# A change to a kernel

A Trainium2 kernel in raw Bass. Each change is traced through the code before it is run; then its result is given, and at the end why.

## The inputs

From the reference program:

~~~python
kernel_name = 'mk_decoder_postln_d1_seqx_r8_88cdb5'
~~~

The reference program's inputs, by name, type and shape:

~~~text
x: float32 [8, 256, 128]
ctx_1024: float32 [8, 512, 128]
L0_attn_ln_gamma: float32 [128]
L0_attn_ln_beta: float32 [128]
L0_attn_w_qkv: float32 [128, 3072]
L0_attn_w_out: float32 [1024, 128]
L0_attn_log_temp: float32 [1]
L0_xattn_Wq: float32 [128, 128]
L0_xattn_bq: float32 [128]
L0_xattn_Wk: float32 [128, 128]
L0_xattn_bk: float32 [128]
L0_xattn_Wv: float32 [128, 128]
L0_xattn_bv: float32 [128]
L0_xattn_ln_gamma: float32 [128]
L0_xattn_ln_beta: float32 [128]
L0_ffn_W1: float32 [512, 128]
L0_ffn_b1: float32 [512]
L0_ffn_W2: float32 [128, 512]
L0_ffn_b2: float32 [128]
~~~

## The kernel

This version passes the check below. Parts that the changes do not touch are left out, as marked.

~~~python
from contextlib import ExitStack
import numpy as np
import concourse.bass as bass
from concourse import mybir
F32, BF16 = mybir.dt.float32, mybir.dt.bfloat16
I16, U16, I32 = mybir.dt.int16, mybir.dt.uint16, mybir.dt.int32
ALU = mybir.AluOpType
ACT = mybir.ActivationFunctionType
AX = mybir.AxisListType
P = 128
B, N, D = 8, 256, 128
S = 512
HEADS, DH = 16, 64
INNER = HEADS * DH
TOK = B * N
TILES = TOK // P
OFFSET = 129.0
GROUPS = HEADS // 4
UNIT = 1024
BANK = 512
HID = 512
HC = HID // P
XHEADS = 16
XDH = D // XHEADS
EPS = 1e-5
TINY = 1e-8
STAGES = 4
KB = 512
FLOOR = -0.5 + 2.0 ** -16
GROW = float(np.nextafter(np.float32(127.25 / 127), np.float32(0)))
FINE = 2.0 ** 14
def head_of(g, pos):
    return 4 * g + 2 * (pos % 2) + pos // 2
def decoder_layer(nc, x, ctx_in, at_g, at_b, w_qkv, w_out, log_temp, x_wq, x_bq, x_wk, x_bk, x_wv,
# ... lines 35 to 37 left out
    with ctx:
        ctx.enter_context(nc.allow_non_contiguous_dma(reason="small vectors"))
        mem = ctx.enter_context(nc.sbuf_tensor("mem", [P, 200 * KB], BF16))
        def at(kb, shape, dt):
            n = int(np.prod(shape)) * (2 if dt in (F32, I32) else 1)
            start = int(kb * KB)
            v = mem[:, start:start + n]
            if dt != BF16:
                v = v.bitcast(dt)
            if len(shape) > 1:
                names = "abcd"[:len(shape)]
                v = v.rearrange(f"p ({' '.join(names)}) -> p {' '.join(names)}",
                                **{c: s for c, s in zip(names[1:], shape[1:])})
            return v
        def sb(name, shape, dt=F32):
            return ctx.enter_context(nc.sbuf_tensor(name, shape, dt))
        ps = ctx.enter_context(nc.psum_tensor("ps", [P, 8, BANK], F32))
        def sem(name):
            if name not in sems:
                sems[name] = ctx.enter_context(nc.semaphore(name))
            return sems[name]
# ... lines 59 to 96 left out
        e_ring = at(160, [4, 4, N], F32)
        y_ring = at(176, [4, 4, N], I16)
        fine_ring = at(184, [2, 2, UNIT], I16)
# ... lines 100 to 113 left out
        o_cv = o_codes.rearrange("p (bb e) h j n -> p bb e h (j n)", e=2)[:, :, :, 2]
        t_b = t_fine.bitcast(I16).rearrange("p (bb h) g j n -> p bb h g j n", h=2)
        def o_pair(bb, u):
            return o_fv[:, bb, u // 2, (u % 2) * UNIT:(u % 2 + 1) * UNIT]
# ... lines 118 to 121 left out
        b2_b = at(145, [1, D], F32)
        p_i = at(146, [TILES, D], I16)
        xr = at(0, [TILES, D], F32)
        x1 = at(8, [TILES, D], F32)
        x1T = at(16, [TOK], F32)
        t1 = at(24, [TILES, D], F32)
        t2 = at(32, [TILES, D], F32)
        x2 = at(40, [TILES, D], F32)
        x2_i = at(48, [TILES, D], I16)
        x2_c = at(52, [TILES, D], BF16)
        x2T = at(56, [TOK], BF16)
        hid = at(60, [HC, TOK], F32)
        hid_i = at(92, [HC, TOK], I16)
        hid_c = at(108, [HC, TOK], BF16)
        x1b = at(160, [TILES, D], F32)
        x2b = at(168, [TILES, D], F32)
        t3 = at(176, [TILES, D], F32)
        y_out = at(32, [TILES, D], F32)
        ident = sb("ident", [P, P])
        ones = sb("ones", [P, P])
        ident_b = sb("ident_b", [P, P], BF16)
        ones_b = sb("ones_b", [3, P], BF16)
        w1T = sb("w1T", [P, HID], BF16)
        w2T = sb("w2T", [P, HC, D], BF16)
        fold1 = sb("fold1", [P, 8, P], I16)
        fold2 = fold1[:, :, 0:DH]
        diag = fold1[:].bitcast(F32).rearrange("p (k x) n -> p k (x n)", x=2)
        run_o = fold1[:].bitcast(BF16).rearrange("p (o x) n -> p o (x n)", o=1)
        r_run = sb("r_run", [P, 2, 4])
        fine_c = sb("fine_c", [P, 4])
        row_inv = sb("row_inv", [P, 4, 4])
        r_now = sb("r_now", [P, 4, 4])
        row_max = sb("row_max", [P, 2, 8])
        neg_max = sb("neg_max", [P, 4, 4])
        row_sum = sb("row_sum", [P, 4, 4])
        stats = at(199, [TILES, 6], F32)
        mv = at(199.5, [TILES, 2], F32)
        sd = sb("sd", [P, TILES])
        rsd = sb("rsd", [P, TILES])
        newton = at(199.75, [TILES], F32)
        var_eps = at(199.875, [TILES], F32)
        nmr = at(199.875, [TILES], F32)
        d_max = sb("d_max", [P, 24])
        c = sb("c", [P, 64])
        cb = sb("cb", [P, 16], BF16)
        ci = sb("ci", [P, 4], I32)
        cs_col = sb("cs_col", [P, B])
        gbc = sb("gbc", [P, 2])
        gb_i = sb("gb_i", [P, 2], I16)
        xbv_col = sb("xbv_col", [P, B])
        xbv_rest = sb("xbv_rest", [P, B])
        xbv_bf = sb("xbv_bf", [P, 3, B], BF16)
# ... lines 174 to 177 left out
        lt = sb("lt", [P, 1])
        k_i = sb("k_i", [P, 1], I16)
        m6, x6 = sb("m6", [P, 6]), sb("x6", [P, 6])
        s4, i4 = sb("s4", [P, 4]), sb("i4", [P, 4])
# ... lines 182 to 185 left out
        def col(name):
            names.setdefault(name, len(names))
            assert len(names) <= 64
            return c[:, names[name]:names[name] + 1]
        block = ctx.enter_context(nc.Block())
        QKV_UNITS = 12
        QKV_MAX_DVE = (3, 7, 11)
        QKV_CODE_DVE = (2, 5, 8, 11)
        DOT_UNITS = 8
        DOT_MAX_DVE = (3, 7)
        QKV_MAX_RING = 4
        QKV_RING = 3
        DOT_RING = 4
        def rank(u, mine):
            return sum(1 for k in range(u + 1) if k in mine)
        def split(n, dve):
            return [u for u in range(n) if u not in dve], list(dve)
        @block.sync
        def _(sp):
# ... lines 205 to 211 left out
            t_g = t_fine.rearrange("p b g j n -> p (b g) j n")
            def stage_group(phase, grp, slot):
                sp.wait_ge(sem(f"dots_{phase}_unit"), 2 * grp + 2)
                sp.dma_start(stage[:, slot], qk_g[:, grp]).then_inc(sem(f"staged_{phase}{slot}"), 16)
            n_act, n_dve = QKV_UNITS - len(QKV_CODE_DVE), len(QKV_CODE_DVE)
            for s in range(STAGES):
# ... lines 218 to 220 left out
            with sp.Fori(0, B * GROUPS // STAGES - 1) as it:
                for s in range(STAGES):
                    stage_group("max", it * STAGES + s + STAGES, s)
            def transpose_group(grp, slot):
                sp.wait_ge(sem("fine"), 2 * grp + 6)
                sp.dma_start_transpose(
                    t_g[:, grp], fine_ring[:, slot].rearrange("p c n -> p (c n)").bitcast(BF16),
                ).then_inc(sem(f"transposed{slot}"), 16)
            sp.wait_ge(sem("xm_whole"), 1)
            sp.dma_start(m_dram, xm).then_inc(sem("xm_saved"), 16)
            sp.wait_ge(sem("dots_max_unit"), B * DOT_UNITS + 2 * STAGES)
            for s in range(STAGES):
                stage_group("codes", s, s)
# ... lines 234 to 241 left out
            def stage_v(b, h):
                sp.wait_ge(sem("av_group"), b * 4 + 12)
                sp.dma_start(v_stage[:, h], v_b[:, b]).then_inc(sem(f"v_staged{h}"), 16)
            for s in range(2):
                transpose_group(B * GROUPS - STAGES + s, s % 2)
            sp.wait_ge(sem("dots_codes_unit"), B * DOT_UNITS + 2 * STAGES)
            sp.dma_start(w_out_again, w_out.rearrange("(j p) d -> p j d", p=P)).then_inc(sem("w_out_again"), 16)
            sp.wait_ge(sem("exp_done"), B * DOT_UNITS + 4)
            stage_v(0, 0)
            for s in range(2, STAGES):
                transpose_group(B * GROUPS - STAGES + s, s % 2)
            sp.wait_ge(sem("transposed0"), 16 + 16 * B * GROUPS // 2)
            stage_v(1, 1)
            with sp.Fori(0, B // 2 - 1) as bb:
# ... lines 256 to 272 left out
        def _(pool):
            pl = nc.gpsimd
            count = [0]
            def link(ins):
                ins.then_inc(sem("pool_chain"), 1)
                count[0] += 1
                pool.wait_ge(sem("pool_chain"), count[0])
            pl.memset(ones[:], 1.0)
            pl.memset(ones_b[:], 1.0)
# ... lines 282 to 299 left out
            eye = ident[0:B, 0:B].rearrange("p (b o) -> p b o", o=1).to_broadcast((B, B, D))
            pool.wait_ge(sem("bkv_loaded"), 32)
            pl.tensor_tensor(bk_sel, bkv[:, 0:1].to_broadcast((B, B, D)), eye, ALU.mult)
            pl.tensor_tensor(bv_sel, bkv[:, 1:2].to_broadcast((B, B, D)), eye, ALU.mult)
            pool.wait_ge(sem("ctx_loaded"), 16)
            ctx_v = ctx_sb.rearrange("p (b k) d -> p b k d", k=4)
            link(pl.tensor_tensor(ctx_sum, ctx_v[:, :, 0], ctx_v[:, :, 1], ALU.add))
            link(pl.tensor_tensor(ctx_sum, ctx_sum, ctx_v[:, :, 2], ALU.add))
            pl.tensor_tensor(ctx_sum, ctx_sum, ctx_v[:, :, 3], ALU.add).then_inc(sem("ctx_sum"), 1)
            pool.wait_ge(sem("lt_loaded"), 16)
            link(pl.tensor_scalar(col("lt"), lt[:], 88.0, -80.0, ALU.min, ALU.max))
            link(pl.tensor_scalar(k_i[:], col("lt"), float(np.log2(np.e)), 0.0, ALU.mult, ALU.add))
# ... lines 312 to 320 left out
                link(pl.tensor_tensor(col("p"), col("p"), col("r"), ALU.mult))
                link(pl.tensor_scalar(col("p"), col("p"), 1.0, 1.0 / f, ALU.mult, ALU.add))
            link(pl.tensor_scalar(k_i[:], col("k"), 128.0, 127.0 * 128, ALU.mult, ALU.add))
            link(pl.tensor_scalar(col("2k"), k_i[:].bitcast(BF16), 1.0, 0.0, ALU.mult, ALU.add))
            pl.tensor_tensor(col("temp_raw"), col("p"), col("2k"), ALU.mult).then_inc(sem("temp_raw"), 1)
            pool.wait_ge(sem("qkv_scale"), 1)
            pl.memset(run_max, 0.0).then_inc(sem("run_max_zero"), 1)
            pool.wait_ge(sem("xm_ready"), 1)
            pl.tensor_tensor(xm, xm, ident[:].rearrange("p (o d) -> p o d", o=1).to_broadcast((P, B, D)),
                             ALU.add).then_inc(sem("xm_whole"), 1)
            pool.wait_ge(sem("xbv_ready"), 1)
            rest = xbv_col
            for k in range(3):
                link(pl.tensor_scalar(xbv_bf[:, k], rest[:], 1.0, 0.0, ALU.mult, ALU.add))
                ins = pl.tensor_scalar(xbv_parts[:, k], xbv_bf[:, k], 1.0, 0.0, ALU.mult, ALU.add)
                if k < 2:
                    link(ins)
                    link(pl.tensor_tensor(xbv_rest[:], rest[:], xbv_parts[:, k], ALU.subtract))
                    rest = xbv_rest
            ins.then_inc(sem("xbv_parts"), 1)
            pool.sem_inc(sem("fine"), 4)
            pool.sem_inc(sem("r_fine"), 4)
            with pool.Fori(0, B) as b:
                for u in range(DOT_UNITS):
                    unit = b * DOT_UNITS + u
                    pool.wait_ge(sem("row_inv"), unit + 5)
                    pl.tensor_tensor(r_now[:, u % 4], row_inv[:, u % 4], fine_c[:], ALU.mult)\
                        .then_inc(sem("r_fine"), 1)
                    pool.wait_ge(sem("r_fine"), unit + 5)
                    if u % 2 == 0:
                        pool.wait_ge(sem(f"transposed{(u // 2) % 2}"), (b * 2 + u // 4 + 1) * 16)
                    pool.sem_inc(sem("fine_begun"), 1)
                    for pos in range(4):
                        ins = pl.tensor_scalar(fine_ring[:, (u // 2) % 2, u % 2, pos * N:(pos + 1) * N],
                                               e_ring[:, u % 4, pos], r_now[:, u % 4, pos:pos + 1], FLOOR,
                                               ALU.mult, ALU.add)
                    ins.then_inc(sem("fine"), 1)
            v_pairs = v_codes.rearrange("p (b c) n -> p b c n", c=2)
            pool.wait_ge(sem("cast_v"), GROUPS * len(QKV_CODE_DVE))
            pool.wait_ge(sem("cast_a"), GROUPS * (QKV_UNITS - len(QKV_CODE_DVE)) + 4)
            with pool.Fori(0, B // 2) as bb:
                for h in range(2):
                    pool.wait_ge(sem("av_group"), bb * 8 + 4 * h + 12)
                    pl.tensor_tensor(v_sum[:, h], v_pairs[:, bb * 2 + h, 0], v_pairs[:, bb * 2 + h, 1], ALU.add)\
                        .then_inc(sem("v_sum"), 1)
            for bb in range(B // 2):
                pool.wait_ge(sem("o_i_act"), bb + 1)
                pl.tensor_scalar(o_cv[:, bb, 1], o_iv[:, bb, 1], 1.0, 0.0, ALU.mult, ALU.add)\
                    .then_inc(sem("o_codes_odd"), 1)
            def x1_beta(q):
                pool.wait_ge(sem("x1_part"), q + 1)
                pl.tensor_tensor(x1b[:, 4 * q:4 * q + 4], x1[:, 4 * q:4 * q + 4],
                                 gb_x[:, 1:2].to_broadcast((P, 4, D)), ALU.add).then_inc(sem("x1b_ready"), 1)
            def gamma_n2(q):
                pool.wait_ge(sem("n2_ready"), q + 1)
                pl.tensor_tensor(t1[:, 4 * q:4 * q + 4], t2[:, 4 * q:4 * q + 4],
                                 gb_x[:, 0:1].to_broadcast((P, 4, D)), ALU.mult).then_inc(sem("n2_scaled"), 1)
            def x2_b2(q):
                pool.wait_ge(sem("x2_ready"), q + 1)
                pl.tensor_tensor(x2b[:, 4 * q:4 * q + 4], x2[:, 4 * q:4 * q + 4],
                                 b2_b.to_broadcast((P, 4, D)), ALU.add).then_inc(sem("x2b_ready"), 1)
            pool.wait_ge(sem("rows_again"), 48)
            for step, q in (
                    (x1_beta, 0), (x1_beta, 1), (x1_beta, 2), (x1_beta, 3), (gamma_n2, 0), (gamma_n2, 1),
                    (gamma_n2, 2), (x2_b2, 0), (x2_b2, 1), (gamma_n2, 3), (x2_b2, 2), (x2_b2, 3)):
                step(q)
            pool.wait_ge(sem("hid_inv"), 1)
            pl.tensor_scalar(hid_i[:, 2], hid[:, 2], col("inv"), 0.0, ALU.mult, ALU.add)\
                .then_inc(sem("hid_i_pool"), 1)
        @block.tensor
        def _(pe):
            te = nc.tensor
            def mm(o_, l_, r_, start=True, stop=True):
                return te.matmul(o_, l_, r_, start=start, stop=stop)
            n_across = [0]
            def across(bank, src, n):
                n_across[0] += 1
                pe.wait_ge(sem("diagonals"), n_across[0])
                for k in range(0, n, 4):
                    m = min(4, n - k)
                    last = mm(ps[:, bank + k // 4, 0:m * P],
                              ones[:], src[:, k:k + m].rearrange("p k n -> p (k n)"))
                last.then_inc(sem("across"), 1)
# ... lines 404 to 438 left out
            mm(ps[0:B, 4, 0:D], cs_col[:], xw_T[:, 1], True, False)
            mm(ps[0:B, 4, 0:D], s512[:], bkv[0:1, 1], False, True).then_inc(sem("r2_ps"), 1)
            w5 = w_codes.rearrange("p (s g j c) -> p s g j c", s=3, g=GROUPS, j=2)
            w_v = w_codes[:, 2 * INNER:3 * INNER]
            hT_t = hT_codes.rearrange("p (g k n) -> p g k n", g=GROUPS, k=4)
            def qkv_unit(gi, u, slot):
                for k in range(2):
                    if u < 8:
                        jj, kind, half = u // 4, (u // 2) % 2, u % 2
                        tok = half * UNIT + k * BANK
                        last = mm(ps[:, 2 * slot + k, :], w5[:, kind, gi, jj], hT_codes[:, tok:tok + BANK])
                    else:
                        last = mm(ps[:, 2 * slot + k, :], hT_t[:, gi, u - 8], w_v[:, k * BANK:(k + 1) * BANK])
                return last
            def free_slot(i, u, n, ring, dve, act_sem, dve_sem):
                acts, dves = split(n, dve)
                old = u - ring
                back = 1 if old < 0 else 0
                old %= n
                if old in dves:
                    pe.wait_ge(sem(dve_sem), (i + 1 - back) * len(dves) + rank(old, dves))
                else:
                    pe.wait_ge(sem(act_sem), (i + 1 - back) * len(acts) + rank(old, acts))
            pe.wait_ge(sem("a1_ready"), 1)
            pe.wait_ge(sem("r2_ready"), 1)
# ... lines 464 to 502 left out
            last.then_inc(sem("mlp_T_ps"), 1)
            def dots_unit(u, slot):
                cq, st = u % 2, stage[:, u // 2]
                for pos in (0, 2, 1, 3):
                    part = slice(DH * (pos // 2), DH * (pos // 2) + DH)
                    last = mm(ps[:, 2 * slot + pos // 2, (pos % 2) * N:(pos % 2 + 1) * N],
                              st[part, pos % 2, cq * P:(cq + 1) * P], st[part, 2 + pos % 2, :])
                return last
# ... lines 511 to 522 left out
            pe.sem_inc(sem("dots_codes_unit"), 2 * STAGES)
            pe.sem_inc(sem("av_group"), 16)
            pe.sem_inc(sem("y_ready_u"), 3)
            across(7, diag, 1)
            with pe.Fori(0, B) as b:
                for u in range(DOT_UNITS):
                    if u % 2 == 0:
                        pe.wait_ge(sem(f"staged_codes{u // 2}"), b * 16 + 16)
                    pe.wait_ge(sem("y_ready_u"), b * DOT_UNITS + u + 1)
                    dots_unit(u, u % DOT_RING).then_inc(sem("dots_codes_unit"), 1)
            across(0, diag, 1)
            pe.wait_ge(sem("attn_scale"), 1)
            with pe.Fori(0, B // 2) as bb:
                for h in range(2):
                    pe.wait_ge(sem("v_sum"), bb * 2 + h + 1)
                    pe.wait_ge(sem(f"v_staged{h}"), bb * 16 + 16)
                    for g in range(GROUPS):
                        slot = 2 * h + g // 2
                        if g % 2 == 0:
                            pe.wait_ge(sem("o_read"), bb * 4 + slot + 1)
                        pe.wait_ge(sem("t_codes"), bb * 8 + 4 * h + g + 1)
                        tc_ = t_codes[:, g].rearrange("p (c o m) n -> p c o m n", c=2, o=4)
# ... lines 545 to 558 left out
            for b in range(B):
                pe.wait_ge(sem("o_codes_odd" if b % 2 else "o_codes"), b // 2 + 1)
                for cq in range(2):
                    t = 2 * b + cq
# ... lines 563 to 568 left out
            def transpose_x1(q):
                pe.wait_ge(sem("x1_part"), q + 1)
                for t in range(4 * q, 4 * q + 4):
                    last = te.transpose(ps[:, 4 + t // 4, (t % 4) * P:(t % 4 + 1) * P], x1[:, t], ident[:])
                last.then_inc(sem("x1T_ps"), 1)
            def cross_attention(q):
                pe.wait_ge(sem("x1T_ready"), q + 1)
                rows = xbv_again[:, 2 * q:2 * q + 2].rearrange("k b (o d) -> k b o d", o=1)
                mm(ps[:, q].rearrange("p (b o d) -> p b o d", b=2, o=2), ones_b[:],
                   rows.to_broadcast((3, 2, 2, D)), True, False)
                for t in range(4 * q, 4 * q + 4):
                    last = mm(ps[:, t // 4, (t % 4) * P:(t % 4 + 1) * P], x1T[:, t * P:(t + 1) * P],
                              xm_again[:, t // 2], False, t % 4 == 3)
                last.then_inc(sem("att_ps"), 1)
# ... lines 583 to 596 left out
            for u in range(2 * HC):
                hc, h = u // 2, u % 2
                if u < 2:
                    pe.wait_ge(sem("x2T_act" if h else "x2T_dve"), 1)
                if u >= 4:
                    pe.wait_ge(sem("gelu_done"), u - 3)
# ... lines 603 to 615 left out
        def _(act):
# ... lines 617 to 626 left out
            def sqrt_of(name):
                act.wait_ge(sem(name + "_var"), 1)
                sc.activation(sd[:], mv[:, :, 1], ACT.Sqrt, bias=col("eps"), scale=1.0)\
                    .then_inc(sem(name + "_sd"), 1)
# ... lines 631 to 653 left out
            def max_units(phase, n, iters, dve, ring, scale):
                acts, _ = split(n, dve)
                act.sem_inc(sem(f"{phase}_max_act"), len(acts))
                prime = 2 * STAGES if phase == "dots" else 0
                with act.Fori(0, iters) as i:
                    for k, u in enumerate(acts):
                        act.wait_ge(sem(f"{phase}_max_unit"), i * n + u + 1 + prime)
                        act.wait_ge(sem(f"{phase}_folded"), i * len(acts) + k + 1)
                        s = 2 * (u % ring)
                        sc.activation(abs_t[:, k % 3], ps[:, s:s + 2].rearrange("p a n -> p (a n)"),
                                      ACT.Abs, scale=scale).then_inc(sem(f"{phase}_max_act"), 1)
# ... lines 665 to 690 left out
            act.sem_inc(sem("exp_done"), 4)
            scale_reg = act.alloc_register("s_dots_bits")
            act.reg_load(scale_reg, col("s_dots")[0:1].bitcast(I32))
            with act.Fori(0, B) as b:
                for u in range(DOT_UNITS):
                    unit = b * DOT_UNITS + u
                    if u % 2 == 0:
                        act.wait_ge(sem("neg_max"), b * 4 + u // 2 + 1)
                    act.wait_ge(sem("fine"), unit + 1)
                    for pos in range(4):
                        ins = sc.activation(e_ring[:, u % 4, pos], y_ring[:, u % 4, pos], ACT.Exp,
                                            scale=scale_reg, bias=neg_max[:, u % 4, pos:pos + 1],
                                            accum_out=row_sum[:, u % 4, pos:pos + 1])
                    ins.then_inc(sem("exp_done"), 1)
            act.sem_inc(sem("o_abs"), 4)
            act.sem_inc(sem("o_read"), 4)
# ... lines 707 to 723 left out
            def sqrt_part(name, q):
                act.wait_ge(sem(name + "_var"), q + 1)
                sc.activation(sd[:, 4 * q:4 * q + 4], mv[:, 4 * q:4 * q + 4, 1], ACT.Sqrt, bias=col("eps"),
                              scale=1.0).then_inc(sem(name + "_sd"), 1)
            def x1T_part(q):
                act.wait_ge(sem("x1T_ps"), q + 1)
                sc.activation(x1T[:, q * BANK:(q + 1) * BANK], ps[:, 4 + q, :], ACT.Copy).then_inc(sem("x1T_ready"), 1)
            def norm2(q):
                act.wait_ge(sem("ln2_shift"), q + 1)
                for t in range(4 * q, 4 * q + 4):
                    ins = sc.activation(t2[:, t], ps[:, t // 4, (t % 4) * P:(t % 4 + 1) * P], ACT.Identity,
                                        scale=rsd[:, t:t + 1], bias=nmr[:, t:t + 1])
                ins.then_inc(sem("n2_ready"), 1)
            def sqrt1(q):
                sqrt_part("ln1", q)
            def sqrt2(q):
                sqrt_part("ln2", q)
            def sqrt3(q):
                sqrt_part("ln3", q)
# ... lines 743 to 764 left out
        def _(dve):
            ve = nc.vector
            count = [0]
            def link(ins):
                ins.then_inc(sem("dve_chain"), 1)
                count[0] += 1
                dve.wait_ge(sem("dve_chain"), count[0])
            def ts(o_, i_, s1, s2, op0, op1=None):
                if op1 is None:
                    return ve.tensor_scalar(o_, i_, s1, None, op0)
                return ve.tensor_scalar(o_, i_, s1, s2, op0, op1)
            def absmax(o_, i_):
                return ve.tensor_reduce(o_, i_, AX.X, ALU.max, apply_absolute_value=True)
            def across(vals, n, dg, bank, res):
                across_send(vals, n, dg)
                across_take(n, bank, res)
            n_taken = [0]
            def across_send(vals, n, dg):
                for k in range(n):
                    ins = ts(dg[:, k], ident[:], vals[:, k:k + 1], None, ALU.mult)
                ins.then_inc(sem("diagonals"), 1)
            def across_take(n, bank, res):
                n_taken[0] += 1
                dve.wait_ge(sem("across"), n_taken[0])
                for k in range(0, n, 4):
                    m = min(4, n - k)
                    ins = ve.tensor_reduce(res[:, k:k + m],
                                           ps[:, bank + k // 4, 0:m * P].rearrange("p (k n) -> p k n", n=P),
                                           AX.X, ALU.max)
                link(ins)
            def scale_of(grown, n, s_out, inv_out, factor=1.0):
                t_, ti, tu = cb[:, 0:n], cb[:, 0:n].bitcast(I16), cb[:, 0:n].bitcast(U16)
                link(ts(t_, grown, factor, TINY * GROW, ALU.mult, ALU.max))
                link(ts(ti, tu, float(1 - 6 * 128), None, ALU.add))
                link(ts(ti, ti, 0x7F80, None, ALU.bitwise_and))
                link(ts(cb[:, 8:8 + n].bitcast(I16), ti, -1.0, float(0x7F00), ALU.mult, ALU.add))
                ve.tensor_copy(s_out, t_)
                link(ve.tensor_copy(inv_out, cb[:, 8:8 + n]))
            def norm(dst, src, t):
                return ts(dst[:, t], src[:, t], mv[:, t, 0:1], rsd[:, t:t + 1], ALU.subtract, ALU.mult)
# ... lines 805 to 874 left out
            EARLY = 1
# ... lines 876 to 900 left out
            def whole_max(phase, runs, n_d, factor):
                for k in range(1, runs.shape[1]):
                    link(ve.tensor_tensor(runs[:, 0], runs[:, 0], runs[:, k], ALU.max))
                link(ve.tensor_reduce(col("m"), runs[:, 0], AX.X, ALU.max))
                if n_d:
                    link(ve.tensor_reduce(col("md"), d_max[:, 0:n_d], AX.X, ALU.max))
                    link(ts(cb[:, 0:1], col("md"), factor, None, ALU.mult))
                    link(ts(col("m"), cb[:, 0:1], col("m"), None, ALU.max))
# ... lines 909 to 927 left out
            def cast_unit(gi, u):
                if u in dves:
                    k = dves.index(u)
                    dve.wait_ge(sem("qkv_code_dve"), (gi + 1) * len(dves) + k + 1)
                    src = code_i[:, 4 + k]
                else:
                    k = acts.index(u)
                    dve.wait_ge(sem("qkv_code_act"), (gi + 1) * len(acts) + k + 1)
                    src = code_i[:, k % 4]
                if u < 8:
                    jj, kind, half = u // 4, (u // 2) % 2, u % 2
                    ins = ve.tensor_copy(qk_h[:, half, :, gi, 2 * kind + jj], src.rearrange("p (b n) -> p b n", n=N))
                else:
                    ins = ve.tensor_copy(v_g[:, gi, u - 8], src)
                if u in acts:
                    ins.then_inc(sem("cast_a"), 1)
                else:
                    ins.then_inc(sem("cast_v"), 1)
            with dve.Fori(0, GROUPS) as gi:
                for u in range(QKV_UNITS):
                    if u in dves:
                        dve.wait_ge(sem("qkv_code_unit"), gi * QKV_UNITS + u + 1)
                        s = 2 * (u % QKV_RING)
                        ts(code_i[:, 4 + dves.index(u)], ps[:, s:s + 2].rearrange("p a n -> p (a n)"),
                           col("g_qkv"), FLOOR, ALU.mult, ALU.add).then_inc(sem("qkv_code_dve"), 1)
                    if u:
                        cast_unit(gi, u - 1)
                cast_unit(gi, QKV_UNITS - 1)
            dve.wait_ge(sem("run_max_zero"), 2)
            max_pass("dots", DOT_UNITS, B, DOT_MAX_DVE, DOT_RING)
            whole_max("dots", run_max, len(DOT_MAX_DVE) * B, col("temp_grow"))
            across(col("m"), 1, diag, 7, col("x"))
            scale_of(col("x"), 1, col("s_dots"), col("i_dots"), factor=col("s_qq"))
            link(ts(col("g_dots"), col("s_qq"), col("temp"), col("i_dots"), ALU.mult, ALU.mult))
            ts(col("ns_dots"), col("s_dots"), -1.0, None, ALU.mult).then_inc(sem("dots_scale"), 1)
            dve.wait_ge(sem("dots_scale"), 1)
            dve.wait_ge(sem("xbv_rows"), 1)
            dve.sem_inc(sem("y_ready_u"), 1)
            for slot in range(2):
                dve.sem_inc(sem(f"transposed{slot}"), 16)
            def codes(unit, k):
                dve.wait_ge(sem("dots_codes_unit"), unit + 2 * STAGES + 1)
                dve.wait_ge(sem("exp_done"), unit + 1)
                ts(y_ring[:, k].rearrange("p h n -> p (h n)"),
                   ps[:, 2 * k:2 * k + 2].rearrange("p a n -> p (a n)"),
                   col("g_dots"), FLOOR, ALU.mult, ALU.add).then_inc(sem("y_ready_u"), 1)
            def row_reciprocals(unit, k):
                dve.wait_ge(sem("exp_done"), unit + 5)
                dve.wait_ge(sem("r_fine"), unit + 1)
                ve.reciprocal(row_inv[:, k], row_sum[:, k]).then_inc(sem("row_inv"), 1)
            def fold_reciprocals(grp, half):
                dve.wait_ge(sem("row_inv"), 2 * grp + 2)
                dve.wait_ge(sem("r_folded"), grp + 1)
                ve.tensor_tensor(r_run[:], r_run[:], row_inv[:, 2 * half:2 * half + 2], ALU.max)\
                    .then_inc(sem("r_folded"), 1)
            def step(grp, half, new, old):
                y = y_ring[:, 2 * half:2 * half + 2].rearrange("p u h n -> p (u h) n")
                dve.wait_ge(sem("y_ready_u"), 2 * grp + 6)
                ve.tensor_tensor(fold1[:], y[:, :, 0:P], y[:, :, P:N], ALU.max).then_inc(sem("fold1"), 1)
                fold_reciprocals(grp, half)
                dve.wait_ge(sem("fold1"), grp + 1)
                ve.tensor_tensor(fold2, fold1[:, :, 0:DH], fold1[:, :, DH:P], ALU.max).then_inc(sem("fold2"), 1)
                if old:
                    row_reciprocals(2 * grp - 2, 2 * (1 - half))
                dve.wait_ge(sem("fold2"), grp + 1)
                ve.tensor_reduce(row_max[:, half], fold2, AX.X, ALU.max).then_inc(sem("row_max"), 1)
                dve.wait_ge(sem("row_max"), grp + 1)
                ts(neg_max[:, 2 * half:2 * half + 2].rearrange("p u h -> p (u h)"), row_max[:, half],
                   col("ns_dots"), None, ALU.mult).then_inc(sem("neg_max"), 1)
                for k in range(2):
                    if new:
                        codes(2 * grp + 2 + k, 2 * (1 - half) + k)
                    if old and k == 1:
                        row_reciprocals(2 * grp - 1, 2 * (1 - half) + 1)
            groups = B * GROUPS
            ve.memset(r_run[:], 0.0)
            ve.memset(row_inv[:], 0.0).then_inc(sem("row_inv"), 4)
            dve.wait_ge(sem("row_inv"), 4)
            dve.sem_inc(sem("r_folded"), 1)
            codes(0, 0)
            codes(1, 1)
            step(0, 0, True, False)
            with dve.Fori(0, groups // 2 - 1) as i:
                for k in range(2):
                    step(i * 2 + 1 + k, 1 - k, True, True)
            step(groups - 1, 1, False, True)
            for k in range(2):
                row_reciprocals(2 * groups - 2 + k, 2 + k)
            for k in range(2):
                fold_reciprocals(groups + k, k)
            dve.wait_ge(sem("r_folded"), groups + 3)
            link(ve.tensor_reduce(col("m"), r_run[:].rearrange("p u h -> p (u h)"), AX.X, ALU.max))
            link(ts(col("m"), col("m"), GROW, None, ALU.mult))
            across(col("m"), 1, diag, 0, col("x"))
            scale_of(col("x"), 1, col("s_attn"), col("i_attn"))
            ts(col("s_av"), col("s_attn"), col("s_qkv"), None, ALU.mult)
            ts(col("g_fine"), col("i_attn"), 1.0 / FINE, None, ALU.mult).then_inc(sem("attn_scale"), 1)
            dve.wait_ge(sem("attn_scale"), 1)
            dve.wait_ge(sem("w_out_again"), 16)
            link(ts(w_out_i, w_out_again, i4[:, 3:4], None, ALU.mult))
            link(ve.tensor_copy(w_out_codes, w_out_i))
            ve.memset(run_o, 0.0)
            ve.memset(abs_o[:, 1:4], 0.0)
            for slot in range(2):
                dve.wait_ge(sem(f"transposed{slot}"), 16 + 16 * B * GROUPS // 2)
            link(ve.memset(minus, -OFFSET))
            dve.sem_inc(sem("o_folded"), 1)
            def fold_o(nth, k):
                dve.wait_ge(sem("o_abs"), nth + 2)
                dve.wait_ge(sem("o_folded"), nth + 1)
                ve.tensor_tensor(run_o[:, 0], run_o[:, 0], abs_o[:, k], ALU.max).then_inc(sem("o_folded"), 1)
            with dve.Fori(0, B // 2) as bb:
                for h in range(2):
                    for g in range(GROUPS):
                        grp = bb * 8 + 4 * h + g
                        dve.wait_ge(sem("av_group"), grp + 13)
                        ts(t_codes[:, g], t_b[:, bb, h, g], col("g_fine"), FLOOR + OFFSET, ALU.mult, ALU.add)\
                            .then_inc(sem("t_codes"), 1)
                        if g % 2 == 1:
# ... lines 1047 to 1058 left out
            with dve.Fori(0, B // 2) as bb:
                ts(o_iv[:, bb, 0], o_fv[:, bb, 0], col("g_o"), FLOOR, ALU.mult, ALU.add).then_inc(sem("o_i"), 1)
                dve.wait_ge(sem("o_i"), bb + 1)
                ve.tensor_copy(o_cv[:, bb, 0], o_iv[:, bb, 0]).then_inc(sem("o_codes"), 1)
# ... lines 1063 to 1074 left out
            def quarter(q):
                return slice(4 * q, 4 * q + 4)
            def tile_stats(q, src, done):
                for t in range(4 * q, 4 * q + 4):
                    ins = ve.bn_stats(stats[:, t], src(t))
                ins.then_inc(sem(done), 1)
            def moments(name, q, stats_done):
                dve.wait_ge(sem(stats_done), q + 1)
                for t in range(4 * q, 4 * q + 4):
                    ins = ve.bn_aggr(mv[:, t], stats[:, t])
                ins.then_inc(sem(name + "_var"), 1)
            def factor(name, q):
                dve.wait_ge(sem(name + "_sd"), q + 1)
                ve.reciprocal(rsd[:, quarter(q)], sd[:, quarter(q)]).then_inc(sem(name + "_rsd"), 1)
            def normalise(name, dst, src, q, done):
                dve.wait_ge(sem(name + "_rsd"), q + 1)
                for t in range(4 * q, 4 * q + 4):
                    ins = norm(dst, src, t)
                ins.then_inc(sem(done), 1)
            def residual(q):
                dve.wait_ge(sem("p_i"), q + 1)
                ve.scalar_tensor_tensor(xr[:, quarter(q)], p_i[:, quarter(q)], col("s_proj"),
                                        x_again[:, quarter(q)], ALU.mult, ALU.add).then_inc(sem("xr"), 1)
            def stats1(q):
                dve.wait_ge(sem("xr"), q + 1)
                tile_stats(q, lambda t: xr[:, t], "ln1_stats")
            def moments1(q):
                moments("ln1", q, "ln1_stats")
            def factor1(q):
                factor("ln1", q)
            def norm1(q):
                normalise("ln1", x1, xr, q, "x1_part")
            def stats2(q):
                dve.wait_ge(sem("att_ps"), q + 1)
                tile_stats(q, lambda t: ps[:, t // 4, (t % 4) * P:(t % 4 + 1) * P], "ln2_stats")
            def moments2(q):
                moments("ln2", q, "ln2_stats")
            def factor2(q):
                factor("ln2", q)
            def shift2(q):
                dve.wait_ge(sem("ln2_rsd"), q + 1)
                ve.scalar_tensor_tensor(nmr[:, quarter(q)], mv[:, quarter(q), 0], -1.0, rsd[:, quarter(q)],
                                        ALU.mult, ALU.mult).then_inc(sem("ln2_shift"), 1)
            def sum3(q):
                dve.wait_ge(sem("n2_scaled"), q + 1)
                dve.wait_ge(sem("x1b_ready"), q + 1)
                ve.tensor_tensor(t3[:, quarter(q)], t1[:, quarter(q)], x1b[:, quarter(q)], ALU.add)\
                    .then_inc(sem("t3"), 1)
            def stats3(q):
                dve.wait_ge(sem("t3"), q + 1)
                tile_stats(q, lambda t: t3[:, t], "ln3_stats")
            def moments3(q):
                moments("ln3", q, "ln3_stats")
            def factor3(q):
                factor("ln3", q)
            def norm3(q):
                normalise("ln3", x2, t3, q, "x2_ready")
            def extremes(q):
                dve.wait_ge(sem("x2_ready"), q + 1)
                x2f = x2[:, quarter(q)].rearrange("p t d -> p (t d)")
                ve.tensor_reduce(m8[:, 0, q:q + 1], x2f, AX.X, ALU.max)
                ve.tensor_reduce(m8[:, 1, q:q + 1], x2f, AX.X, ALU.min, negate=True).then_inc(sem("x2_m"), 1)
            for step, q in (
                    (residual, 0), (residual, 1), (stats1, 0), (stats1, 1), (moments1, 0), (moments1, 1),
# ... lines 1139 to 1149 left out
            def affine(name, src_max, bank, s_out):
                across(src_max, 2, diag, bank, x2c[:])
                link(ve.tensor_tensor(col("range"), x2c[:, 0:1], x2c[:, 1:2], ALU.add))
                link(ts(s_out, col("range"), 1.0 / 255, TINY, ALU.mult, ALU.max))
                ve.reciprocal(col("inv"), s_out).then_inc(sem(name + "_inv"), 1)
                dve.wait_ge(sem(name + "_inv"), 1)
                link(ts(gb_i[:, 0:1], x2c[:, 1:2], col("inv"), None, ALU.mult))
                link(ts(col("zp"), gb_i[:, 0:1], -128.0, -128.0, ALU.add, ALU.max))
                link(ts(col("zp"), col("zp"), 127.0, None, ALU.min))
                ts(col("lo"), col("zp"), -1.0, -128.0, ALU.mult, ALU.add)
                link(ts(col("hi"), col("zp"), -1.0, 127.0, ALU.mult, ALU.add))
# ... lines 1161 to 1163 left out
            for h in range(2):
                half = slice(8 * h, 8 * h + 8)
                link(ts(x2_i[:, half], x2[:, half], col("inv"), col("lo"), ALU.mult, ALU.max))
                ts(x2_c[:, half], x2_i[:, half], col("hi"), None, ALU.min).then_inc(sem("x2_codes"), 1)
            dve.wait_ge(sem("x2T_ps"), 1)
            ve.tensor_copy(x2T[:, 0:UNIT], ps[:, 6].bitcast(BF16)).then_inc(sem("x2T_dve"), 1)
# ... lines 1170 to 1179 left out
            for hc in (0, 1, 2, 3):
                if hc in (1, 3):
                    dve.wait_ge(sem("hid_i_act"), hc // 2 + 1)
                if hc == 2:
                    dve.wait_ge(sem("hid_i_pool"), 1)
                ts(hid_c[:, hc], hid_i[:, hc], col("lo"), col("hi"), ALU.max, ALU.min).then_inc(sem("hid_codes"), 1)
            def output(q):
                dve.wait_ge(sem("x2b_ready"), q + 1)
                dve.wait_ge(sem("mlp_ps"), q + 1)
                ve.scalar_tensor_tensor(xr[:, quarter(q)], ps[:, q].rearrange("p (t d) -> p t d", d=D),
                                        col("s_hw2"), x2b[:, quarter(q)], ALU.mult, ALU.add).then_inc(sem("y_sum"), 1)
            def stats4(q):
                dve.wait_ge(sem("y_sum"), q + 1)
                tile_stats(q, lambda t: xr[:, t], "ln4_stats")
            def moments4(q):
                moments("ln4", q, "ln4_stats")
            def factor4(q):
                factor("ln4", q)
            def norm4(q):
                normalise("ln4", y_out, xr, q, "y_ready")
# ... lines 1200 to 1205 left out
_INS = ["x", "ctx_1024", "L0_attn_ln_gamma", "L0_attn_ln_beta", "L0_attn_w_qkv", "L0_attn_w_out",
# ... lines 1207 to 1209 left out
def kernel(**inputs):
# ... lines 1211 to 1214 left out
    for name in _INS:
        a = np.ascontiguousarray(inputs[name])
        arrays[f"in_{name}"] = a
        args.append(nc.dram_tensor(f"in_{name}", a.shape, mybir.dt.from_np(a.dtype), kind="ExternalInput").ap())
    out = nc.dram_tensor("out_0", (B, N, D), F32, kind="ExternalOutput").ap()
    m_dram = nc.dram_tensor("xattn_matrix", (P, B, D), F32).ap()
    bv_dram = nc.dram_tensor("xattn_row", (3 * B, D), BF16).ap()
# ... lines 1222 to 1225 left out
~~~

## The check

Each version is built for the chip and then run in the instruction-level simulator with its race detector on. The run must end, and the outputs must be finite and agree with the reference within bounds. A version can fail by a data race, a semaphore race, a deadlock, NaN or inf, wrong values, a read of memory that it has not written, or a refusal by the build. The simulator fills memory that was never written with NaN and refuses most reads of bytes that still belong to an earlier tile.

## Change 1, to the kernel above

~~~diff
--- before.py
+++ after.py
@@ -144,12 +144,12 @@
         w1T = sb("w1T", [P, HID], BF16)
         w2T = sb("w2T", [P, HC, D], BF16)
         fold1 = sb("fold1", [P, 8, P], I16)
-        fold2 = fold1[:, :, 0:DH]
         diag = fold1[:].bitcast(F32).rearrange("p (k x) n -> p k (x n)", x=2)
+        shift = diag[:, 2:4].rearrange("p k n -> p (k n)")
         run_o = fold1[:].bitcast(BF16).rearrange("p (o x) n -> p o (x n)", o=1)
-        r_run = sb("r_run", [P, 2, 4])
+        sum_run = sb("sum_run", [P, 2, 4])
+        row_code = sb("row_code", [P, 2, 8], I16)
         fine_c = sb("fine_c", [P, 4])
-        row_inv = sb("row_inv", [P, 4, 4])
         r_now = sb("r_now", [P, 4, 4])
         row_max = sb("row_max", [P, 2, 8])
         neg_max = sb("neg_max", [P, 4, 4])
@@ -339,22 +339,28 @@
                     rest = xbv_rest
             ins.then_inc(sem("xbv_parts"), 1)
             pool.sem_inc(sem("fine"), 4)
-            pool.sem_inc(sem("r_fine"), 4)
-            with pool.Fori(0, B) as b:
+            def row_scale(unit, k):
+                pool.wait_ge(sem("exp_done"), unit + 5)
+                pl.tensor_tensor(r_now[:, k], fine_c[:], row_sum[:, k], ALU.divide).then_inc(sem("r_fine"), 1)
+            def fine_unit(b, u, last):
+                unit = b * DOT_UNITS + u
+                if u % 2 == 0:
+                    pool.wait_ge(sem(f"transposed{(u // 2) % 2}"), (b * 2 + u // 4 + 1) * 16)
+                for pos in range(4):
+                    if pos == 0:
+                        pool.wait_ge(sem("r_fine"), unit + 1)
+                    if pos == 3 and not last:
+                        row_scale(unit + 1, (u + 1) % 4)
+                    ins = pl.tensor_scalar(fine_ring[:, (u // 2) % 2, u % 2, pos * N:(pos + 1) * N],
+                                           e_ring[:, u % 4, pos], r_now[:, u % 4, pos:pos + 1], FLOOR,
+                                           ALU.mult, ALU.add)
+                ins.then_inc(sem("fine"), 1)
+            row_scale(0, 0)
+            with pool.Fori(0, B - 1) as b:
                 for u in range(DOT_UNITS):
-                    unit = b * DOT_UNITS + u
-                    pool.wait_ge(sem("row_inv"), unit + 5)
-                    pl.tensor_tensor(r_now[:, u % 4], row_inv[:, u % 4], fine_c[:], ALU.mult)\
-                        .then_inc(sem("r_fine"), 1)
-                    pool.wait_ge(sem("r_fine"), unit + 5)
-                    if u % 2 == 0:
-                        pool.wait_ge(sem(f"transposed{(u // 2) % 2}"), (b * 2 + u // 4 + 1) * 16)
-                    pool.sem_inc(sem("fine_begun"), 1)
-                    for pos in range(4):
-                        ins = pl.tensor_scalar(fine_ring[:, (u // 2) % 2, u % 2, pos * N:(pos + 1) * N],
-                                               e_ring[:, u % 4, pos], r_now[:, u % 4, pos:pos + 1], FLOOR,
-                                               ALU.mult, ALU.add)
-                    ins.then_inc(sem("fine"), 1)
+                    fine_unit(b, u, False)
+            for u in range(DOT_UNITS):
+                fine_unit(B - 1, u, u == DOT_UNITS - 1)
             v_pairs = v_codes.rearrange("p (b c) n -> p b c n", c=2)
             pool.wait_ge(sem("cast_v"), GROUPS * len(QKV_CODE_DVE))
             pool.wait_ge(sem("cast_a"), GROUPS * (QKV_UNITS - len(QKV_CODE_DVE)) + 4)
@@ -961,62 +967,56 @@
             link(ts(col("g_dots"), col("s_qq"), col("temp"), col("i_dots"), ALU.mult, ALU.mult))
             ts(col("ns_dots"), col("s_dots"), -1.0, None, ALU.mult).then_inc(sem("dots_scale"), 1)
             dve.wait_ge(sem("dots_scale"), 1)
+            link(ts(col("shift"), col("g_dots"), 1.0e-30, None, ALU.max))
+            link(ve.reciprocal(col("shift"), col("shift")))
+            for k in range(2):
+                ins = ts(shift[:, k * P:(k + 1) * P], ones[:], col("shift"), FLOOR, ALU.mult, ALU.mult)
+            link(ins)
             dve.wait_ge(sem("xbv_rows"), 1)
             dve.sem_inc(sem("y_ready_u"), 1)
             for slot in range(2):
                 dve.sem_inc(sem(f"transposed{slot}"), 16)
-            def codes(unit, k):
+            def codes(unit, half, k):
+                slot = 2 * half + k
                 dve.wait_ge(sem("dots_codes_unit"), unit + 2 * STAGES + 1)
                 dve.wait_ge(sem("exp_done"), unit + 1)
-                ts(y_ring[:, k].rearrange("p h n -> p (h n)"),
-                   ps[:, 2 * k:2 * k + 2].rearrange("p a n -> p (a n)"),
-                   col("g_dots"), FLOOR, ALU.mult, ALU.add).then_inc(sem("y_ready_u"), 1)
-            def row_reciprocals(unit, k):
-                dve.wait_ge(sem("exp_done"), unit + 5)
-                dve.wait_ge(sem("r_fine"), unit + 1)
-                ve.reciprocal(row_inv[:, k], row_sum[:, k]).then_inc(sem("row_inv"), 1)
-            def fold_reciprocals(grp, half):
-                dve.wait_ge(sem("row_inv"), 2 * grp + 2)
-                dve.wait_ge(sem("r_folded"), grp + 1)
-                ve.tensor_tensor(r_run[:], r_run[:], row_inv[:, 2 * half:2 * half + 2], ALU.max)\
-                    .then_inc(sem("r_folded"), 1)
+                for pos in range(4):
+                    ins = ve.tensor_tensor_reduce(
+                        y_ring[:, slot, pos], ps[:, 2 * slot + pos // 2, (pos % 2) * N:(pos % 2 + 1) * N], shift,
+                        col("g_dots"), -3.0e38, ALU.add, ALU.max, row_max[:, half, 4 * k + pos:4 * k + pos + 1])
+                ins.then_inc(sem("y_ready_u"), 1)
+            def fold_sums(grp, half):
+                dve.wait_ge(sem("exp_done"), 2 * grp + 6)
+                dve.wait_ge(sem("sum_folded"), grp + 1)
+                ve.tensor_tensor(sum_run[:], sum_run[:], row_sum[:, 2 * half:2 * half + 2], ALU.min)\
+                    .then_inc(sem("sum_folded"), 1)
             def step(grp, half, new, old):
-                y = y_ring[:, 2 * half:2 * half + 2].rearrange("p u h n -> p (u h) n")
                 dve.wait_ge(sem("y_ready_u"), 2 * grp + 6)
-                ve.tensor_tensor(fold1[:], y[:, :, 0:P], y[:, :, P:N], ALU.max).then_inc(sem("fold1"), 1)
-                fold_reciprocals(grp, half)
-                dve.wait_ge(sem("fold1"), grp + 1)
-                ve.tensor_tensor(fold2, fold1[:, :, 0:DH], fold1[:, :, DH:P], ALU.max).then_inc(sem("fold2"), 1)
+                ts(row_code[:, half], row_max[:, half], 1.0, None, ALU.mult).then_inc(sem("row_code"), 1)
                 if old:
-                    row_reciprocals(2 * grp - 2, 2 * (1 - half))
-                dve.wait_ge(sem("fold2"), grp + 1)
-                ve.tensor_reduce(row_max[:, half], fold2, AX.X, ALU.max).then_inc(sem("row_max"), 1)
-                dve.wait_ge(sem("row_max"), grp + 1)
-                ts(neg_max[:, 2 * half:2 * half + 2].rearrange("p u h -> p (u h)"), row_max[:, half],
+                    fold_sums(grp - 2, half)
+                dve.wait_ge(sem("row_code"), grp + 1)
+                ts(neg_max[:, 2 * half:2 * half + 2].rearrange("p u h -> p (u h)"), row_code[:, half],
                    col("ns_dots"), None, ALU.mult).then_inc(sem("neg_max"), 1)
+                if new:
+                    for k in range(2):
+                        codes(2 * grp + 2 + k, 1 - half, k)
+            groups = B * GROUPS
+            ve.memset(sum_run[:], 3.0e38).then_inc(sem("sum_folded"), 1)
+            for k in range(2):
+                codes(k, 0, k)
+            step(0, 0, True, False)
+            step(1, 1, True, False)
+            with dve.Fori(0, groups // 2 - 2) as i:
                 for k in range(2):
-                    if new:
-                        codes(2 * grp + 2 + k, 2 * (1 - half) + k)
-                    if old and k == 1:
-                        row_reciprocals(2 * grp - 1, 2 * (1 - half) + 1)
-            groups = B * GROUPS
-            ve.memset(r_run[:], 0.0)
-            ve.memset(row_inv[:], 0.0).then_inc(sem("row_inv"), 4)
-            dve.wait_ge(sem("row_inv"), 4)
-            dve.sem_inc(sem("r_folded"), 1)
-            codes(0, 0)
-            codes(1, 1)
-            step(0, 0, True, False)
-            with dve.Fori(0, groups // 2 - 1) as i:
-                for k in range(2):
-                    step(i * 2 + 1 + k, 1 - k, True, True)
+                    step(i * 2 + 2 + k, k, True, True)
+            step(groups - 2, 0, True, True)
             step(groups - 1, 1, False, True)
             for k in range(2):
-                row_reciprocals(2 * groups - 2 + k, 2 + k)
-            for k in range(2):
-                fold_reciprocals(groups + k, k)
-            dve.wait_ge(sem("r_folded"), groups + 3)
-            link(ve.tensor_reduce(col("m"), r_run[:].rearrange("p u h -> p (u h)"), AX.X, ALU.max))
+                fold_sums(groups - 2 + k, k)
+            dve.wait_ge(sem("sum_folded"), groups + 1)
+            link(ve.tensor_reduce(col("m"), sum_run[:].rearrange("p u h -> p (u h)"), AX.X, ALU.min))
+            link(ve.reciprocal(col("m"), col("m")))
             link(ts(col("m"), col("m"), GROW, None, ALU.mult))
             across(col("m"), 1, diag, 0, col("x"))
             scale_of(col("x"), 1, col("s_attn"), col("i_attn"))
~~~

### Trace

1. The hunks in order.
 - Tiles: `fold2`, `r_run` and `row_inv` go. `shift = diag[:, 2:4]` (256 fp32 inside `fold1`), `sum_run` and `row_code` arrive.
 - Pool: `row_scale` divides `fine_c` by `row_sum` into `r_now`. The primes and waits of `r_fine` change, the waits on `row_inv` go, and the increment of `fine_begun` goes. The last b is peeled.
 - Vector setup: `col("shift")` and `shift` are filled.
 - Vector codes: four `tensor_tensor_reduce` per unit replace one `tensor_scalar` and also write `row_max`. `row_code` and `fold_sums` replace the fold tree and the reciprocals. The loop runs over `groups // 2 - 2`.
 - Tail: min of `sum_run`, then one reciprocal.

2. Does `shift` collide with other users of `fold1`? `fold1` is 8*128 int16, so `diag` is [P, 4, 128] fp32. `diag[:, 2:4]` is the upper half. `across(col("m"), 1, diag, 7, ...)` and the later bank 0 one write and read `diag[:, 0]` only. The old `fold1` tree is gone. `ve.memset(run_o, 0.0)` clears all of it, but only after the last `codes`. The two fills are issued in order on one strict FIFO engine, and `link(ins)` waits on the second before any `codes`. `ones` comes from a Pool memset far earlier, already used by the PE's first `across`, whose results Vector has taken. No unwritten or trampled bytes here.

3. Are the values of `codes` the same? Argument order reads as (in0 add in1) * scale, then a max seeded with -3.0e38. `(ps + FLOOR/g) * g` equals `ps*g + FLOOR`. Rounding the sum costs up to 2^-24 relative, near 7.6e-6 at a code of 127, against a margin of 2^-16 = 1.5e-5 in `FLOOR`. At ps = 0 the result is -0.49998, which still rounds to 0. `col("g_dots")` is behind a `link`, and `max 1.0e-30` keeps the reciprocal finite. At worst an occasional code moves by one.

4. Is the maximum the maximum of the codes? `row_max` holds the fp32 value before conversion. `ts(row_code[:, half], row_max[:, half], 1.0, ...)` converts it to int16. Rounding is monotone, so the rounded maximum equals the maximum of the rounded elements. Column `4 * k + pos` matches `neg_max[:, 2*half:2*half+2]` flattened as u, h. The mapping holds.

5. Legality of the new operands. `tensor_tensor_reduce` has one PSUM input and one SBUF input, which respects the limit of one PSUM tensor input that the Trainium skill's PSUM page gives. Its output is int16 in SBUF. Each slice `ps[:, 2*slot + pos//2, (pos%2)*N : ...]` lies in one bank and matches what `dots_unit` wrote for that pos. A [P,1] fp32 scale is a pointer scalar. Whether the builder takes it as `scale` is not printed, nor does the Trainium skill say. `ALU.divide` on Pool uses three fp32 SBUF operands, none in PSUM; support for that op is likewise not stated. Nothing printed refuses either.

6. Vector counts. `y_ready_u` is primed to 4 (3 from PE, 1 from Vector). Unit v makes it v+5. Step 0 waits 6, units 0 and 1. Step 1 waits 8, units 2 and 3, issued by step 0 with `codes(2 + k, 1, k)`. Slots are `2*half+k`: 2 and 3, equal to unit % 4. In the loop i=0, k=0 gives grp 2, half 0; i=13, k=1 gives grp 29, half 1 (groups = 32, 14 trips). Then come 30 and 31. `row_code` gains one per step and is waited at grp+1. Step 31 has `new` False, after units 62 and 63. Complete.

7. `sum_folded`: the memset gives 1 and fold 0 waits 1. Step 31 folds group 29; the tail folds 30 and 31 with halves 0 and 1. The total is 33, equal to `groups + 1`. `exp_done` for fold 31 needs 2*31+6 = 68, and the total is 4+64 = 68. The min of sums followed by a reciprocal gives the old maximum of reciprocals.

8. Can Scalar overwrite `row_sum` before `fold_sums` has read it? Units of group grp reuse the slots of grp-2. `exp` for group grp waits `neg_max` at grp+1. In `step(grp)` the `neg_max` write is issued after `fold_sums(grp - 2, half)`. The Trainium skill's TensorE page states that Vector's queue is strict FIFO; its VectorE page says the next op does not start until the pipe empties. Its stale-data warning concerns a reader following a writer on that engine; here the earlier instruction is a read, and its reader's successor signals. For the tail folds there is no later exp. This closes, although it is the thinnest ordering in the change.

9. Same-engine read after write on Vector. `row_max` to `row_code` is behind `y_ready_u`, which the last reduce of the group increments. `row_code` to `neg_max` is behind the `row_code` wait. `sum_run` is behind `sum_folded`. `row_max[:, 1-half]` is overwritten by `codes` in step grp after its reader of step grp-1, whose completion was waited. `neg_max` half reuse: `fold_sums` waits `exp_done` 2*grp+2, meaning unit 2*grp-3 is done, so group grp-2's reads of `neg_max` are finished. `y_ring` reuse: `exp_done` unit+1 means unit-4 is done.

10. Pool counts. `r_fine` starts at 0. `row_scale(0, 0)` waits `exp_done` 5, unit 0 finished, and makes it 1; `fine_unit` waits unit+1 = 1. At pos 3 of unit 0, `row_scale(1, 1)` waits 6, unit 1 finished. At b=0, u=7 it prepares unit 8 in slot 0. The last, unit 63, has `last` True. There are 64 increments, and unit 63 waits 64. `e_ring` of each unit is covered by the same `exp_done` wait in its `row_scale`.

11. Does the early wait close a cycle? Pool, inside unit v, needs exp of v+1. That exp waits `fine` at v+2, and `fine` is already v+4. It needs `neg_max` of its group, hence Vector `codes(v+1)`, which waits `exp_done` v+2, unit v-3. `fold_sums` waits only for group grp-2. With v = 2g+1, group g+1 must be staged; the first four groups are staged up front. The steady loop of `sp` is left out, but its transposes need `fine` 2*grp+6, older units. No cycle appears in printed lines.

12. Overwrites around Pool. Exp of unit v+4 waits `fine` v+5, after Pool finished unit v, and `row_scale(v)` was waited before it. `r_now[:, (u+1) % 4]` was last read by unit v-3 on the same Pool; `row_scale(v+1)` waits for exp of unit v+1, which waits `fine` v+2, after Pool finished unit v-3. The first read of `fine_c` was after `row_inv` 5 from Vector. Now it is after `exp_done` 5, which depends on Vector's `neg_max`, so an earlier Vector writer would still be ordered.

13. Removed signals. `row_inv`, `r_folded`, `fold1`, `fold2` and `row_max` semaphores lose waits and increments together in the printed lines. `fine_begun` loses its only printed increment; no printed line waits on it, and the relevant `sp` and Scalar lines are partly left out. The number of names under `assert len(names) <= 64` cannot be formed. Removed tiles outweigh added ones in space.

14. Weighing: no fault follows from the printed lines. The riskiest new access is Vector's read of `row_sum` in `fold_sums`, closed by the later `neg_max` increment that Scalar waits on. Residual risk lies in the acceptance of `tensor_tensor_reduce` with a pointer scale, Pool divide, and an unseen waiter on `fine_begun`. The forecast is a pass.

Verdict before the run: it passes the check (chance of passing: 73 in 100).

### Result

The version was refused by the build.

~~~text
AssertionError: tensor_tensor on nc.gpsimd: divide with in0 dt.float32, in1 dt.float32 and out dt.float32 has no Pool-engine datapath: with a floating-point out the Pool engine runs only pow, or add, subtract and mult on floating-point inputs (neuron-cc: NCC_IBIR766 "the Pool engine only supports pow/add/subtract/mult for float TensorTensor", or NCC_IXCG966 / NCC_IXCG083 when in0 is a 32- or 64-bit integer); use nc.vector.tensor_tensor
  line 1222, in kernel: decoder_layer(nc, *args, out, m_dram, bv_dram)
  line 272, in decoder_layer: @block.gpsimd
  line 358, in _: row_scale(0, 0)
  line 344, in row_scale: pl.tensor_tensor(r_now[:, k], fine_c[:], row_sum[:, k], ALU.divide).then_inc(sem("r_fine"), 1)
~~~

## Trying a fix

The build refuses `ALU.divide` in `pl.tensor_tensor` for fp32 `in0`, `in1` and `out`: with a floating-point out, Pool runs only pow, add, subtract and mult. The trace back names the first call, `row_scale(0, 0)`, made before the loops over units, and the message is about the operation and its dtypes, so neither a count nor a wait is at fault. The change replaced Vector's reciprocal and Pool's multiply by this one division of `fine_c` by `row_sum`. Step 5 looked at its dtypes and memories but left the operation open. One repair is to supply the same quotient from operations that the message lists, and keep it on Pool, with `row_inv` still gone: `row_sum` to the power -1, then a multiply by `fine_c`. The power needs a written exponent tile, and the multiply needs a wait on the power's completion. All 64 quotients come from this helper; no other printed line divides.

~~~diff
--- before.py
+++ after.py
@@ -152,4 +152,5 @@
         fine_c = sb("fine_c", [P, 4])
         r_now = sb("r_now", [P, 4, 4])
+        neg_one = sb("neg_one", [P, 4])
         row_max = sb("row_max", [P, 2, 8])
         neg_max = sb("neg_max", [P, 4, 4])
@@ -342,5 +343,7 @@
             def row_scale(unit, k):
                 pool.wait_ge(sem("exp_done"), unit + 5)
-                pl.tensor_tensor(r_now[:, k], fine_c[:], row_sum[:, k], ALU.divide).then_inc(sem("r_fine"), 1)
+                pl.tensor_tensor(r_now[:, k], row_sum[:, k], neg_one[:], ALU.pow).then_inc(sem("r_pow"), 1)
+                pool.wait_ge(sem("r_pow"), unit + 1)
+                pl.tensor_tensor(r_now[:, k], r_now[:, k], fine_c[:], ALU.mult).then_inc(sem("r_fine"), 1)
             def fine_unit(b, u, last):
                 unit = b * DOT_UNITS + u
@@ -356,4 +359,5 @@
                                            ALU.mult, ALU.add)
                 ins.then_inc(sem("fine"), 1)
+            link(pl.memset(neg_one[:], -1.0))
             row_scale(0, 0)
             with pool.Fori(0, B - 1) as b:
~~~

Both operations are on the message's list. `r_pow` reaches unit + 1 just as `r_fine` does, and `exp_done` at unit + 5 already orders the overwrite of `r_now` after unit - 4. The exponent tile takes 16 bytes per partition, less than `row_inv` gave back. The power's rounding may differ slightly. The larger risk is what this refusal hid: the form of `tensor_tensor_reduce` on Vector, or a left-out waiter on `fine_begun`. A pass is somewhat more likely than not. Chance of passing: 62 in 100.

The patched version passed the check.

The pass confirms that Pool accepts the fp32 power and the multiply, and that their results stay within the bounds; the patched version was not run on a chip. The patch cures the fault for the check and keeps the division's work on Pool. It gives up the single instruction: each unit now takes two, with a wait on `r_pow` between them. No run tested that wait alone. No other printed line uses `ALU.divide`.

## Why change 1 failed

The rule that decides comes from the builder's message: for a `tensor_tensor` with a floating-point output, Pool runs only pow, or add, subtract and mult on floating-point inputs. All three tiles are F32, since `sb` defaults to it. The kernel before the change stayed inside the limit because the inversion ran on Vector, as `ve.reciprocal(row_inv[:, k], row_sum[:, k])`, and Pool only multiplied by `fine_c`.

On a chip. The build refuses this version, so no program exists and nothing reaches a chip.

The trace in hindsight. Step 5 is where the fault was missed. It reached the exact operands, tested their memory and dtype, and rightly left support for the operation open, but "Nothing printed refuses either" does not show that the build accepts it. Step 14 carried it as residual risk under a forecast of a pass, and that forecast was wrong.

The printed code held a warning. The other Pool `tensor_tensor` calls shown use add, subtract or mult, and the diff replaces a Vector reciprocal plus a Pool `ALU.mult` with the only Pool divide in the printed lines. That makes the operation new to its engine as far as the printed code shows, though only the builder's rule proves the refusal.

The other doubts are answered by the patched version. It keeps `tensor_tensor_reduce` with `col("g_dots")` as scale, so the build takes that form. It also passes without any printed increment of `fine_begun`, so step 13's worry about an unseen waiter did not come true.

To carry over. When a change moves arithmetic to the Pool queue, check the ALU operation itself against what that engine runs for the dtypes of its output and inputs, as well as the operands' memory. For a floating-point `tensor_tensor` there, divide is refused; a power of -1 followed by a multiply, with a wait between them, is accepted.
